# A change to a kernel

A Trainium2 kernel in raw Bass. Each change is traced through the code before it is run; then its result is given, and at the end why.

## The inputs

From the reference program:

~~~python
kernel_name = 'mk_decoder_preln_d2_seqx_r4_6d35db'
~~~

The reference program's inputs, by name, type and shape:

~~~text
x: float32 [16, 256, 256]
ctx_1024: float32 [16, 77, 256]
mask_BxS2_bk1: bool [16, 77]
mask_SxS2_bk1: bool [256, 77]
L0_attn_w_qkv: float32 [256, 768]
L0_attn_b_qkv: float32 [768]
L0_attn_w_out: float32 [256, 256]
L0_attn_b_out: float32 [256]
L0_xattn_Wq: float32 [256, 256]
L0_xattn_bq: float32 [256]
L0_xattn_Wk: float32 [256, 256]
L0_xattn_bk: float32 [256]
L0_xattn_Wv: float32 [256, 256]
L0_xattn_bv: float32 [256]
L0_xattn_Wo: float32 [256, 256]
L0_xattn_bo: float32 [256]
L0_ffn_w1: float32 [8, 256, 512]
L0_ffn_b1: float32 [8, 512]
L0_ffn_w2: float32 [8, 512, 512]
L0_ffn_b2: float32 [8, 512]
L0_ffn_w3: float32 [8, 512, 256]
L0_ffn_b3: float32 [8, 256]
L0_ffn_gate_w: float32 [256, 8]
L0_ffn_gate_b: float32 [8]
L1_attn_Wq: float32 [256, 256]
L1_attn_Wk: float32 [256, 256]
L1_attn_Wv: float32 [256, 256]
L1_attn_Wo: float32 [256, 256]
L1_xattn_Wq: float32 [256, 256]
L1_xattn_bq: float32 [256]
L1_xattn_Wk: float32 [256, 256]
L1_xattn_bk: float32 [256]
L1_xattn_Wv: float32 [256, 256]
L1_xattn_bv: float32 [256]
L1_xattn_Wo: float32 [256, 256]
L1_xattn_bo: float32 [256]
L1_ffn_w_gate: float32 [768, 256]
L1_ffn_w_up: float32 [768, 256]
L1_ffn_w_down: float32 [256, 768]
~~~

## The kernel

This version passes the check below. Parts that the changes do not touch are left out, as marked.

~~~python
import concourse.bass as bass
from concourse import mybir
from contextlib import ExitStack, contextmanager
F32 = mybir.dt.float32
F32R = mybir.dt.float32r
BF16 = mybir.dt.bfloat16
I16 = mybir.dt.int16
U16 = mybir.dt.uint16
U8 = mybir.dt.uint8
I32 = mybir.dt.int32
U32 = mybir.dt.uint32
ALU = mybir.AluOpType
ACT = mybir.ActivationFunctionType
AX = mybir.AxisListType
B, S, D = 16, 256, 256
S2 = 77
S2P = S2 + 1
H = 16
HD = D // H
P = 128
KC = D // P
ST = S // P
TILES = B * ST
EPS = 1e-5
MASKED = -float(2 ** 100)
CTX_TILES = (B * S2 + P - 1) // P
# ... lines 27 to 34 left out
    def sem(name):
        taken.append(nc.alloc_semaphore(f"{phase}_{name}"))
        return taken[-1]
# ... lines 38 to 40 left out
def inverse_deviation(nc, pool, ln, par, chain, n, done):
    nc.gpsimd.tensor_tensor(ln["var_eps"][par][:], ln["mv"][par][:, :, 1], ln["eps"][:], ALU.add).then_inc(chain, 1)
    pool.wait_ge(chain, n + 1)
    nc.gpsimd.tensor_tensor(ln["rstd"][par][:], ln["var_eps"][par][:], ln["half"][:], ALU.pow).then_inc(done, 1)
# ... lines 45 to 47 left out
    ln = {n: [sb(f"{n}{i}", [P, ST] + rest, F32) for i in range(2)]
          for n, rest in (("stats", [6]), ("mv", [2]), ("var_eps", []), ("rstd", []))}
    ln |= {n: sb(n, [P, ST], F32) for n in ("eps", "half")}
# ... lines 51 to 60 left out
def normalise(nc, ln, par, rows, out, normed, b):
    for s in range(ST):
        op = nc.vector.tensor_scalar(out[:, s, :], rows(b, s), ln["mv"][par][:, s, 0:1],
                                     ln["rstd"][par][:, s:s + 1], ALU.subtract, ALU.mult)
    op.then_inc(normed, 1)
# ... lines 66 to 68 left out
MAXW = 72
# ... lines 70 to 72 left out
        self.kind, self.w, self.context, self.masks, self.masks_T = kind, w, context, masks, masks_T
        self.cross = kind in ("cross_pad", "cross_mask")
        self.biased = w["bq"] is not None
# ... lines 76 to 97 left out
R = 32
LOGITS, RANKS = 160, 192
NE, FH = 8, 512
TM = 256
MT = (2 * B * S + NE * (TM - 1)) // TM
# ... lines 103 to 118 left out
        self.weight, self.bias = a["L0_ffn_gate_w"], a["L0_ffn_gate_b"]
# ... lines 120 to 122 left out
        return self.slots_dram[NE * REGION + n * TM:NE * REGION + n * TM + TM, :].rearrange("(s p) d -> p s d", p=P)
# ... lines 124 to 130 stand in the diff
    XN_RING = 4 if route else 1
    tag = layers_in[0].kind
    with ExitStack() as ctx:
        def sb(name, shape, dt):
            return ctx.enter_context(nc.sbuf_tensor(f"{tag}_{name}", shape, dt))
        def pb(name, shape):
            return ctx.enter_context(nc.psum_tensor(f"{tag}_{name}", shape, F32))
        sem = ctx.enter_context(semaphores(nc, tag))
        prob = sb("prob", [P, 2, 2, 2, S + P], F32)
        ln = layernorm_tiles(sb)
        xn = [sb(f"xn{i}", [P, ST, D], F32) for i in range(2)]
# ... lines 142 to 147 left out
        m_cols = sb("m_cols", [P, 2, ST, MAXW], F32R)
        m_rows = sb("m_rows", [P, 2, S], F32R)
        o_aug = sb("o_aug", [P, 4, S], F32)
        recip = sb("recip", [P, ST * H], F32)
        o_tok = sb("o_tok", [P, ST, H, HD], F32)
        oT = sb("oT", [P, KC, S], F32)
        ones_row = sb("ones_row", [1, P], F32)
        bv_wide = sb("bv_wide", [P, KC, P], F32)
# ... lines 156 to 162 left out
            gate_w = sb("gate_w", [P, KC, NE], F32)
            gate_b = sb("gate_b", [P, NE], F32)
# ... lines 165 to 176 left out
        for L in layers_in:
            k = L.kind
            L.wq, L.wk, L.wv, L.wo = (sb(f"{k}_{n}", [P, KC, D], F32) for n in ("wq", "wk", "wv", "wo"))
            L.bq, L.bk, L.bv = (sb(f"{k}_{n}", [P, KC], F32) for n in ("bq", "bk", "bv"))
# ... lines 181 to 192 left out
                L.mask_u8 = sb("mask_u8", [P, ST, S2], U8)
                L.maskT_u8 = sb("maskT_u8", [S2, S], U8)
# ... lines 195 to 197 left out
                L.pad_u8 = sb("pad_u8", [P, B, S2], U8)
                L.padT_u8 = sb("padT_u8", [S2, B], U8)
                L.pad_rows = sb("pad_rows", [P, B, S2P], F32R)
                L.padT = sb("padT", [S2, B], F32)
                L.pad_now = [sb(f"pad_now{i}", [P, S2P], F32R) for i in range(2)]
        ps1 = pb("ps1", [P, 2, 512])
# ... lines 204 to 212 stand in the diff
        bn = sem("bn")
        stat = sem("stat")
        pool_chain = sem("pool_chain")
        scaled_by = sem("scaled_by")
# ... lines 217 to 219 left out
        normed = sem("normed")
        biased = sem("biased")
        ctx_loaded = sem("ctx_loaded")
        ctx_turned = sem("ctx_turned")
        ctx_copied = sem("ctx_copied")
# ... lines 225 to 262 left out
        last_chain = sem("last_chain")
# ... lines 264 to 267 left out
        route_loaded = sem("route_loaded")
        route_filled = sem("route_filled")
# ... lines 270 to 278 left out
        placed = sem("placed")
# ... lines 280 to 286 stand in the diff
        bank = lambda k: misc[:, k, :]
        xT_ps = bank(0).rearrange("p (k t) -> p k t", k=KC)
        q_ps = bank(1).rearrange("p (k t) -> p k t", k=KC)
# ... lines 290 to 295 stand in the diff
            return bank(1)[:, 0:L.ktiles * D].rearrange("p (k h d) -> p (k h) d", k=L.ktiles, d=HD)
        def steps(engine, step):
            done = 0
            for r in range(NL):
                first, turns = B * r + 4, 5
                if merge and r == 0:
                    turns = 4
                if tail and r == NL - 1:
                    first = B * r + 5
# ... lines 305 to 314 left out
        def active(ref, lag):
            return 0 <= ref - lag < N
# ... lines 317 to 326 left out
        def layer_at(ref, lag=0):
            return layers_in[(ref - lag) // B]
# ... lines 329 to 331 left out
        def upto(t, ref, lag, n=1):
# ... lines 333 to 335 left out
        def row_of(i, s):
# ... lines 337 to 344 left out
            return t - (ref // B) * B
# ... lines 346 to 390 stand in the diff
                    sp.dma_start(tail.rows_dram[:, bass.ds(e * ST, ST), :], x_sb[:, bass.ds(e * ST, ST), :])\
                      .then_inc(last_stored[par], 16)
                def step(t, ref):
# ... lines 394 to 399 stand in the diff
                        return
                    nk = layer_at(ref).nk
                    for hf in range(2):
# ... lines 403 to 408 left out
                        elif active(ref, 1):
                            sp.wait_ge(s1_mm, layer_at(ref, 1).groups // 2 * hf + 1)
# ... lines 411 to 423 left out
                if route:
# ... lines 425 to 443 stand in the diff
                    nc.gpsimd.memset(route.ones[:], 1.0)
                    nc.gpsimd.iota(iota_e[:], pattern=[[1, NE]], base=0, channel_multiplier=0,
# ... lines 446 to 448 left out
                    nc.gpsimd.memset(row_before[:], 1.0).then_inc(route_filled, 1)
# ... lines 450 to 493 stand in the diff
                    op.then_inc(biased, 1)
                def gather(t, ref):
# ... lines 496 to 499 left out
                    nc.gpsimd.tensor_copy(got_pos[par][:], merge.pos[:, bass.ds(t * ST, ST), :]).then_inc(got_at, 1)
# ... lines 501 to 519 left out
                def cut(t, ref, qd):
# ... lines 521 to 525 left out
                    if L.kind == "window":
# ... lines 527 to 534 left out
                        for first, width, base in ((R, P, 0), (w1 + 2 * R, P - R, 0)):
                            m = heads[:, :, first:first + width]
                            op = nc.gpsimd.affine_select(out=m, in_=m, compare_op=ALU.is_ge, fill=0.0, base=base,
                                                         pattern=[[0, 4], [-1, width]], channel_multiplier=1)
                        op.then_inc(cut_done, 1)
                    else:
                        for first in (0, P):
                            m = heads[:, :, first:first + P]
                            op = nc.gpsimd.affine_select(out=m, in_=m, compare_op=ALU.is_ge, fill=0.0, base=0,
                                                         pattern=[[0, 4], [1, P]], channel_multiplier=-1)
                        op.then_inc(cut_done, 1)
                def step(t, ref):
                    par = ref % 2
# ... lines 548 to 553 stand in the diff
                            nc.gpsimd.tensor_copy(L.ctx_b[par][:], L.ctxT[:, :, bass.ds(item(t, ref) * S2, S2)])\
                              .then_inc(ctx_ready, 1)
# ... lines 556 to 562 stand in the diff
                        if i == 5 and in_merge(ref, 3):
# ... lines 564 to 583 left out
                    if routing(ref, 7):
# ... lines 585 to 634 stand in the diff
                        op = nc.vector.scalar_tensor_tensor(parts[:, 1, k, 0:nk], psum[:, k, :], bias[:, k:k + 1],
                                                            parts[:, 0, k, 0:nk].bitcast(F32), ALU.add, ALU.subtract)
# ... lines 637 to 745 left out
                def merge_rows(t, ref, n):
# ... lines 747 to 753 left out
                    row = row_of(t, s)
                    weight = merge.gate2[:, bass.ds(t * ST + s, 1), k:k + 1].rearrange("p o k -> p (o k)")
                    nc.vector.scalar_tensor_tensor(row, got[par][:, s, k, :], weight, row, ALU.mult, ALU.add)\
                      .then_inc(merged, 1)
                def stats(t, ref):
                    if merge and ref < B:
                        dve.wait_ge(merged, t * 4 + 4)
# ... lines 761 to 769 stand in the diff
                        if i == 6 and active(ref, 3):
                            dve.wait_ge(o_mm, t - 2)
                            nc.vector.reciprocal(recip[:].unsqueeze(2), o_heads[:, :, HD:HD + 1]).then_inc(recip_done, 1)
# ... lines 773 to 831 left out
                        if i == 6 and active(ref, -1):
                            dve.wait_ge(scaled_by, t + 2)
# ... lines 834 to 851 stand in the diff
            @block.scalar
            def _(act):
# ... lines 854 to 858 left out
                def max_rows(t, lag, hf):
                    act.wait_ge(m_mm, (t - lag) * 2 + hf + 1)
                    nc.scalar.activation(m_rows[0:MAXW, hf, :], bank(0)[0:MAXW, 0:S], ACT.Copy).then_inc(m_ev, 1)
                def exponentials(t, ref, i):
# ... lines 863 to 876 left out
                    if L.kind == "cross_pad":
                        gate(act, act_passed)
                        pad = L.padT[:, bass.ds(item(c, ref - 2), 1)]
# ... lines 880 to 887 stand in the diff
                    if k == 0 and active(ref, 0):
# ... lines 889 to 898 left out
                    out = row_of(e, k) if tail else rowsT[:, k, :]
# ... lines 900 to 905 stand in the diff
                        if i == 5 and routing(ref, 6):
# ... lines 907 to 913 left out
                        if i == 7 and active(ref, 3):
                            act.wait_ge(oT_mm, t - 2)
                            nc.scalar.activation(oT[:], xT_ps, ACT.Copy).then_inc(oT_ev, 1)
                        if active(ref, 2):
                            exponentials(t, ref, i)
                        if i == 0 and active(ref, 0):
                            act.wait_ge(xT_mm, t + 1)
                            nc.scalar.activation(xT[:], xT_ps, ACT.Copy).then_inc(xT_ev, 1)
                        if i == 0 and active(ref, 3):
# ... lines 923 to 925 left out
                            nc.scalar.activation(o_aug[:].rearrange("p i t -> p (i t)"),
                                                 pso[:].rearrange("p i t -> p (i t)"), ACT.Copy).then_inc(o_ev, 1)
# ... lines 928 to 934 left out
                            keep_turned(t, ref, 0)
# ... lines 936 to 970 stand in the diff
                        return
# ... lines 972 to 1070 left out
                def max_out(t, lag, hf):
                    pe.wait_ge(m_lo, (t - lag) * 2 + hf + 1)
                    for s in range(ST):
                        op = nc.tensor.transpose(bank(0)[0:MAXW, s * P:s * P + P], m_cols[:, hf, s, :].bitcast(F32), ident[:])
                    op.then_inc(m_mm, 1)
# ... lines 1076 to 1081 stand in the diff
                        if active(ref, 2):
                            shifted(t, ref, i)
                        if i in (5, 7) and active(ref, 2):
                            pv(t, ref, 2, i // 2 - 1)
                        if i == 0 and active(ref, 0):
                            pe.wait_ge(normed, t + 1)
# ... lines 1088 to 1189 left out
                        if i == 7 and active(ref, 3):
                            O = layer_at(ref, 3)
                            pe.wait_ge(oT_ev, t - 2)
                            for s in range(ST):
                                for k in range(KC):
# ... lines 1195 to 1206 stand in the diff
RING = 3
# ... lines 1208 to 1215 left out
def experts(nc, a, ident, ffn, route):
    with ExitStack() as ctx:
        def sb(name, shape, dt):
            return ctx.enter_context(nc.sbuf_tensor(f"moe_{name}", shape, dt))
        sem = ctx.enter_context(semaphores(nc, "moe"))
        tile_expert = sb("tile_expert", [P, MT], I32)
        tile_row = sb("tile_row", [P, MT], I32)
        base = sb("base", [P, NE], F32)
# ... lines 1224 to 1226 left out
        with ExitStack() as inner:
            def isb(name, shape, dt):
                return inner.enter_context(nc.sbuf_tensor(f"moe_{name}", shape, dt))
# ... lines 1230 to 1235 left out
            row = isb("row", [P, MT], F32)
            end_row = isb("end_row", [P, NE], I32)
            total_ps = inner.enter_context(nc.psum_tensor("moe_total_ps", [P, 512], F32))
            consts, counted, dchain, ends, zeroed = (sem(n) for n in ("consts", "counted", "dchain", "ends", "zeroed"))
# ... lines 1240 to 1283 left out
        with ExitStack() as inner:
            def isb(name, shape, dt):
                return inner.enter_context(nc.sbuf_tensor(f"moe_{name}", shape, dt))
            def ipb(name, banks):
                return inner.enter_context(nc.psum_tensor(f"moe_{name}", [P, banks, 512], F32))
# ... lines 1289 to 1498 left out
        sem = ctx.enter_context(semaphores(nc, "ffn"))
# ... lines 1500 to 1794 left out
def program(nc, a, out):
    with ExitStack() as top:
        ident = top.enter_context(nc.sbuf_tensor("ident", [P, P], F32))
        setup = top.enter_context(nc.semaphore("setup"))
# ... lines 1799 to 1801 left out
        with nc.Block() as block:
            @block.gpsimd
            def _(pool):
                nc.gpsimd.memset(ident[:], 0.0).then_inc(setup, 1)
                pool.wait_ge(setup, 1)
                nc.gpsimd.affine_select(out=ident[:], in_=ident[:], compare_op=ALU.not_equal, fill=1.0, base=0,
                                        pattern=[[-1, P]], channel_multiplier=1).then_inc(setup, 1)
        x_sb = top.enter_context(nc.sbuf_tensor("x_sb", [P, TILES, D], F32))
        x_peak = top.enter_context(nc.sbuf_tensor("x_peak", [P, B], F32))
        ffn = FfnWeights(nc, top)
        layers(nc, a, ident, x_sb, x_flat, ffn, Tail(x_dram.rearrange("(t p) d -> p t d", p=P), x_peak))
        quantised_ffn(nc, x_sb, ident, ffn, x_peak, x_dram, out_flat)
# ... lines 1814 to 1820 stand in the diff
        selects = ctx.enter_context(nc.sbuf_tensor("selects", [P, 5, P], F32R))
        eye = ctx.enter_context(nc.sbuf_tensor("eye", [P, 2, P], BF16))
        picked = ctx.enter_context(nc.sbuf_tensor("picked", [P, 5], F32))
        picked2 = ctx.enter_context(nc.sbuf_tensor("picked2", [P, 4], F32))
        filled, turned = (ctx.enter_context(nc.semaphore(n)) for n in ("filled", "picked_done"))
        x_view = x_flat.rearrange("(t p) d -> p t d", p=P)
# ... lines 1827 to 1840 stand in the diff
                for i in range(2):
                    op = nc.gpsimd.memset(v_aug[i][:, :, :, HD:HD + 1], 1.0)
# ... lines 1843 to 1850 stand in the diff
                        nc.vector.tensor_copy(eye[part, half, 64 * half:64 * half + 64], ident[part, part])
                nc.vector.tensor_tensor(picked[:, 0:4], ident[:, 0:4], ident[:, 4:8], ALU.add)
                nc.vector.tensor_tensor(picked2[:], ident[:, 64:68], ident[:, 68:72], ALU.add)
                nc.vector.tensor_tensor(picked[:, 4:5], ident[:, 0:1], ident[:, 64:65], ALU.add).then_inc(turned, 1)
                dve.wait_ge(turned, 1)
                nc.vector.tensor_tensor(picked[:, 0:4], picked[:, 0:4], picked2[:], ALU.add).then_inc(turned, 1)
# ... lines 1857 to 1859 left out
                nc.vector.tensor_copy(selects[:, 4, :], picked[:, 4:5].to_broadcast([P, P])).then_inc(turned, 1)
        names = {"wq": "Wq", "wk": "Wk", "wv": "Wv", "wo": "Wo", "bq": "bq", "bk": "bk", "bv": "bv", "bo": "bo"}
        def layer(kind):
# ... lines 1863 to 1871 left out
            context = a["ctx_1024"].rearrange("b s d -> (b s) d") if mask else None
# ... lines 1873 to 1879 stand in the diff
    lead = w.shape[:-1]
    return w.reshape(*lead, KC, 2, 4, HD).swapaxes(-1, -2).reshape(*lead, D)
def value_order(w):
    tail = w.shape[1:]
    return w.reshape(2, 2, 2, 2, HD, *tail).swapaxes(1, 2).reshape(D, *tail)
def pack(inputs):
# ... lines 1886 to 1888 left out
    cols = lambda b: b.reshape(NE, FB, P).transpose(0, 2, 1)
# ... lines 1890 to 1896 left out
        part = slice(i * D, i * D + D)
# ... lines 1898 to 1901 left out
    for of, biased in (("L0_xattn", True), ("L1_attn", False), ("L1_xattn", True)):
# ... lines 1903 to 1924 left out
~~~

## The check

Each version is built for the chip and then run in the instruction-level simulator with its race detector on. The run must end, and the outputs must be finite and agree with the reference within bounds. A version can fail by a data race, a semaphore race, a deadlock, NaN or inf, wrong values, a read of memory that it has not written, or a refusal by the build. The simulator fills memory that was never written with NaN and refuses most reads of bytes that still belong to an earlier tile.

## Change 1, to the kernel above

~~~diff
--- before.py
+++ after.py
@@ -124,7 +124,7 @@
 class Tail:
     def __init__(self, rows_dram, peak):
         self.rows_dram, self.peak = rows_dram, peak
-def attention(nc, layers_in, x_sb, q_pair, k_pair, v_aug, ident, selects, eye, merge=None, tail=None, route=None):
+def attention(nc, layers_in, x_sb, q_pair, k_pair, v_aug, ident, selects, eye, merge=None, tail=None, route=None, load=None):
     NL = len(layers_in)
     N = NL * B
     STEPS = N + (7 if route else 5 if tail else 3)
@@ -204,9 +204,12 @@
         ps2 = pb("ps2", [P, 2, 512])
         pso = pb("pso", [P, 2, 512])
         misc = pb("misc", [P, 2, 512])
-        loaded = sem("loaded")
+        loaded = [sem(f"loaded{i}") for i in range(NL)]
+        begun = sem("begun")
+        masks_set = sem("masks_set")
+        widened = sem("widened")
         consts = sem("consts")
-        scaled = sem("scaled")
+        scaled = [sem(f"scaled{i}") for i in range(NL)]
         halved = sem("halved")
         bias_mm = sem("bias_mm")
         bias_done = sem("bias_done")
@@ -280,7 +283,7 @@
         noted = sem("noted")
         sent = [sem(f"sent{i}") for i in range(XN_RING)]
         last_stored = [sem(f"last_stored{i}") for i in range(2)]
-        n_load = sum(4 + (4 if L.biased else 0) + {"cross_mask": 2, "cross_pad": 3}.get(L.kind, 0) for L in layers_in)
+        n_load = [4 + (4 if L.biased else 0) + {"cross_mask": 2, "cross_pad": 3}.get(L.kind, 0) for L in layers_in]
         n_half = sum({"cross_mask": 4}.get(L.kind, 0) for L in layers_in)
         crosses = [L for L in layers_in if L.cross]
         with_bias = [L for L in layers_in if L.biased]
@@ -290,6 +293,8 @@
         o_heads = misc[:, :, :].rearrange("p s (h d) -> p (s h) d", d=VW)
         rows_of = (slice(0, 64), slice(64, 128))
         STACK_DMAS = 8
+        CTX_COPIES = (CTX_TILES + 1) // 2 * len(crosses)
+        ctx_ps = lambda n: (ps2[:, 0, :], ps2[:, 1, :], pso[:, 1, :])[n % 3].rearrange("p (k t) -> p k t", k=KC)
         def k_ps(L):
             return bank(0)[:, 0:KC * L.nk].rearrange("p (k t) -> p k t", k=KC)
         def v_ps(L):
@@ -346,45 +351,52 @@
         with nc.Block() as block:
             @block.sync
             def _(sp):
-                if route:
-                    with nc.allow_non_contiguous_dma(reason="eight columns"):
-                        sp.dma_start(gate_w[:], route.weight.rearrange("(k p) e -> p k e", p=P)).then_inc(route_loaded, 16)
-                        sp.dma_start(gate_b[:], route.bias.rearrange("(o e) -> o e", o=1).to_broadcast([P, NE]))\
-                          .then_inc(route_loaded, 16)
-                    sp.wait_ge(route_filled, 1)
+                def load_layer(r):
+                    L, w = layers_in[r], layers_in[r].w
+                    for name, tile in (("wq", L.wq), ("wk", L.wk), ("wv", L.wv), ("wo", L.wo)):
+                        sp.dma_start(tile[:], w[name].rearrange("(k p) n -> p k n", p=P)).then_inc(loaded[r], 16)
+                        if L.biased and name != "wo":
+                            bias = {"wq": L.bq, "wk": L.bk, "wv": L.bv}[name]
+                            with nc.allow_non_contiguous_dma(reason="a bias a partition"):
+                                sp.dma_start(bias[:], w["b" + name[1]].rearrange("(k p) -> p k", p=P)).then_inc(loaded[r], 16)
+                    if L.biased:
+                        sp.dma_start(L.bo[:], w["bo"].rearrange("(o n) -> o n", o=1)).then_inc(loaded[r], 16)
+                    if L.kind == "cross_mask":
+                        sp.dma_start(L.mask_u8[:], L.masks.rearrange("(s p) k -> p s k", p=P)).then_inc(loaded[r], 16)
+                        sp.dma_start(L.maskT_u8[:], L.masks_T).then_inc(loaded[r], 16)
+                    if L.kind == "cross_pad":
+                        flat = L.masks.rearrange("b k -> (b k)").rearrange("(o n) -> o n", o=1)
+                        for row in (0, 64):
+                            sp.dma_start(L.pad_u8[row:row + 1].rearrange("p b k -> p (b k)"), flat).then_inc(loaded[r], 16)
+                        sp.dma_start(L.padT_u8[:], L.masks_T).then_inc(loaded[r], 16)
+                load_layer(0)
                 for L in crosses:
                     whole = CTX_TILES - 1
                     sp.dma_start(L.ctx_rows[:, 0:whole, :],
                                  L.context[0:whole * P, :].rearrange("(t p) d -> p t d", p=P)).then_inc(ctx_loaded, 16)
                     sp.dma_start(L.ctx_rows[0:B * S2 - whole * P, whole, :], L.context[whole * P:B * S2, :])\
                       .then_inc(ctx_loaded, 16)
-                for L in layers_in:
-                    w = L.w
-                    for name, tile in (("wq", L.wq), ("wk", L.wk), ("wv", L.wv), ("wo", L.wo)):
-                        sp.dma_start(tile[:], w[name].rearrange("(k p) n -> p k n", p=P)).then_inc(loaded, 16)
-                    if L.biased:
-                        for name, tile in (("bq", L.bq), ("bk", L.bk), ("bv", L.bv)):
-                            with nc.allow_non_contiguous_dma(reason="a bias a partition"):
-                                sp.dma_start(tile[:], w[name].rearrange("(k p) -> p k", p=P)).then_inc(loaded, 16)
-                        sp.dma_start(L.bo[:], w["bo"].rearrange("(o n) -> o n", o=1)).then_inc(loaded, 16)
-                    if L.kind == "cross_mask":
-                        sp.dma_start(L.mask_u8[:], L.masks.rearrange("(s p) k -> p s k", p=P)).then_inc(loaded, 16)
-                        sp.dma_start(L.maskT_u8[:], L.masks_T).then_inc(loaded, 16)
-                    if L.kind == "cross_pad":
-                        flat = L.masks.rearrange("b k -> (b k)").rearrange("(o n) -> o n", o=1)
-                        for row in (0, 64):
-                            sp.dma_start(L.pad_u8[row:row + 1].rearrange("p b k -> p (b k)"), flat).then_inc(loaded, 16)
-                        sp.dma_start(L.padT_u8[:], L.masks_T).then_inc(loaded, 16)
-                if n_half:
-                    sp.wait_ge(consts, 1)
-                    sp.wait_ge(scaled, 1)
-                for L in layers_in:
-                    if L.mask_key is None:
-                        continue
-                    nat = L.mask_nat[-1][:]
-                    for part in rows_of:
-                        for half in range(2):
-                            sp.dma_start(L.mask_key[part, half, :], nat[rows_of[half], :]).then_inc(halved, 16)
+                for r in range(1, NL):
+                    load_layer(r)
+                if load:
+                    x_view, _, x_loaded = load
+                    for n in range(1, 4):
+                        quarter = slice(n * TILES // 4, (n + 1) * TILES // 4)
+                        sp.dma_start(x_sb[:, quarter, :], x_view[:, quarter, :]).then_inc(x_loaded, 16)
+                if route:
+                    with nc.allow_non_contiguous_dma(reason="eight columns"):
+                        sp.dma_start(gate_w[:], route.weight.rearrange("(k p) e -> p k e", p=P)).then_inc(route_loaded, 16)
+                        sp.dma_start(gate_b[:], route.bias.rearrange("(o e) -> o e", o=1).to_broadcast([P, NE]))\
+                          .then_inc(route_loaded, 16)
+                def halve_masks():
+                    for r, L in enumerate(layers_in):
+                        if L.mask_key is None:
+                            continue
+                        sp.wait_ge(scaled[r], 1)
+                        nat = L.mask_nat[-1][:]
+                        for part in rows_of:
+                            for half in range(2):
+                                sp.dma_start(L.mask_key[part, half, :], nat[rows_of[half], :]).then_inc(halved, 16)
                 def store(t, ref):
                     e, par = tail_item(t, 4), ref % 2
                     sp.wait_ge(added, t - 3)
@@ -394,6 +406,10 @@
                     par = ref % 2
                     if tail and in_tail(ref, 4):
                         store(t, ref)
+                    if ref == 2 and n_half:
+                        halve_masks()
+                    if route and ref == B - 2:
+                        sp.wait_ge(route_filled, 1)
                     if route and B - 2 <= ref < B - 2 + SPARE:
                         sp.dma_start(route.spare(ref - (B - 2)), route.zeros[:]).then_inc(spare_zeroed, 16)
                     if not active(ref, 0):
@@ -425,19 +441,53 @@
                     sp.wait_ge(spare_zeroed, 16 * SPARE)
             @block.gpsimd
             def _(pool):
-                nc.gpsimd.memset(ones_row[:], 1.0)
-                nc.gpsimd.memset(m_cols[:].bitcast(F32), 0.0)
-                nc.gpsimd.memset(m_rows[:].bitcast(F32), 0.0)
+                nc.gpsimd.memset(ln["eps"][:], EPS)
+                nc.gpsimd.memset(ln["half"][:], -0.5).then_inc(pool_chain, 1)
                 for L in layers_in:
                     if not L.biased:
                         nc.gpsimd.memset(L.bq[:], 0.0)
                         nc.gpsimd.memset(L.bk[:], 0.0)
-                    if L.mask_nat is not None:
-                        for m in L.mask_nat:
-                            nc.gpsimd.memset(m[:], 0.0)
-                    if L.kind == "cross_pad":
-                        nc.gpsimd.memset(L.pad_rows[:].bitcast(F32), 0.0)
-                if route:
+                pool.wait_ge(pool_chain, 1)
+                pool.sem_inc(begun, 1)
+                def constants():
+                    nc.gpsimd.memset(ones_row[:], 1.0)
+                    nc.gpsimd.memset(m_cols[:].bitcast(F32), 0.0)
+                    nc.gpsimd.memset(m_rows[:].bitcast(F32), 0.0)
+                    for L in layers_in:
+                        if L.mask_nat is not None:
+                            for m in L.mask_nat:
+                                nc.gpsimd.memset(m[:], 0.0)
+                        if L.kind == "cross_pad":
+                            nc.gpsimd.memset(L.pad_rows[:].bitcast(F32), 0.0)
+                    if tail or route:
+                        nc.gpsimd.memset(last_ln["eps"][:], EPS)
+                    op = nc.gpsimd.memset(last_ln["half"][:], -0.5)
+                    op.then_inc(last_chain, 1)
+                    pool.wait_ge(last_chain, 1)
+                    selected = 0
+                    for L in layers_in:
+                        if L.kind == "window":
+                            w1 = P + R
+                            for first, off in ((0, 0), (w1, R)):
+                                m = L.mask_nat[0][:, first:first + w1]
+                                nc.gpsimd.affine_select(out=m, in_=m, compare_op=ALU.is_ge, fill=MASKED,
+                                                        base=R - off, pattern=[[1, w1]], channel_multiplier=-1)\
+                                  .then_inc(masks_set, 1)
+                                selected += 1
+                                pool.wait_ge(masks_set, selected)
+                                nc.gpsimd.affine_select(out=m, in_=m, compare_op=ALU.is_ge, fill=MASKED,
+                                                        base=R + off, pattern=[[-1, w1]], channel_multiplier=1)\
+                                  .then_inc(masks_set, 1)
+                                selected += 1
+                        if L.kind == "causal":
+                            for m, sign in zip(L.mask_nat, (1,)):
+                                nc.gpsimd.affine_select(out=m[:, P:3 * P], in_=m[:, P:3 * P], compare_op=ALU.is_ge, fill=MASKED,
+                                                        base=0, pattern=[[0, 2], [-sign, P]], channel_multiplier=sign)\
+                                  .then_inc(masks_set, 1)
+                                selected += 1
+                    pool.wait_ge(masks_set, selected)
+                    pool.sem_inc(consts, 1)
+                def route_constants():
                     pool.sem_inc(noted, 1)
                     pool.sem_inc(rank_read, 1)
                     nc.gpsimd.memset(route.zeros[:], 0.0)
@@ -450,44 +500,14 @@
                     pool.wait_ge(route_filled, 1)
                     nc.gpsimd.affine_select(out=row_before[:], in_=row_before[:], compare_op=ALU.is_gt, fill=0.0, base=0,
                                             pattern=[[1, P]], channel_multiplier=-1).then_inc(route_filled, 1)
-                if tail or route:
-                    nc.gpsimd.memset(last_ln["eps"][:], EPS)
-                    nc.gpsimd.memset(last_ln["half"][:], -0.5).then_inc(last_chain, 1)
-                    pool.wait_ge(last_chain, 1)
-                nc.gpsimd.memset(ln["eps"][:], EPS)
-                nc.gpsimd.memset(ln["half"][:], -0.5).then_inc(pool_chain, 1)
-                pool.wait_ge(pool_chain, 1)
-                selected = 0
-                for L in layers_in:
-                    if L.kind == "window":
-                        w1 = P + R
-                        for first, off in ((0, 0), (w1, R)):
-                            m = L.mask_nat[0][:, first:first + w1]
-                            nc.gpsimd.affine_select(out=m, in_=m, compare_op=ALU.is_ge, fill=MASKED,
-                                                    base=R - off, pattern=[[1, w1]], channel_multiplier=-1)\
-                              .then_inc(pool_chain, 1)
-                            selected += 1
-                            pool.wait_ge(pool_chain, 1 + selected)
-                            nc.gpsimd.affine_select(out=m, in_=m, compare_op=ALU.is_ge, fill=MASKED,
-                                                    base=R + off, pattern=[[-1, w1]], channel_multiplier=1)\
-                              .then_inc(pool_chain, 1)
-                            selected += 1
-                    if L.kind == "causal":
-                        for m, sign in zip(L.mask_nat, (1,)):
-                            nc.gpsimd.affine_select(out=m[:, P:3 * P], in_=m[:, P:3 * P], compare_op=ALU.is_ge, fill=MASKED,
-                                                    base=0, pattern=[[0, 2], [-sign, P]], channel_multiplier=sign)\
-                              .then_inc(pool_chain, 1)
-                            selected += 1
-                pool.wait_ge(pool_chain, 1 + selected)
-                pool.sem_inc(consts, 1)
                 def layernorm(t, ref):
                     pool.wait_ge(stat, t + 1)
-                    inverse_deviation(nc, pool, ln, ref % 2, pool_chain, 1 + selected + t, scaled_by)
+                    inverse_deviation(nc, pool, ln, ref % 2, pool_chain, 1 + t, scaled_by)
                 def add_bias(t, ref):
+                    L = layer_at(ref)
                     pool.wait_ge(normed, t + 1)
-                    pool.wait_ge(bias_done, len(with_bias))
+                    pool.wait_ge(bias_done, with_bias.index(L) + 1)
                     gate(pool, pool_passed)
-                    L = layer_at(ref)
                     row = in_x(t, ref)
                     for s in range(ST):
                         op = nc.gpsimd.tensor_tensor(row(t, s), row(t, s), L.out_bias[:], ALU.add)
@@ -548,6 +568,9 @@
                     if active(ref, 0):
                         L = layer_at(ref)
                         if L.cross:
+                            if ref == B:
+                                pool.wait_ge(ctx_copied, CTX_COPIES)
+                                pool.wait_ge(scaled[1], 1)
                             if ref >= 2:
                                 pool.wait_ge(v_mm, t - 1)
                                 gate(pool, pool_passed)
@@ -556,7 +579,7 @@
                     for i in range(PAIRS_H):
                         if i % 2 and active(ref, 2) and layer_at(ref, 2).cut:
                             cut(t, ref, i // 2)
-                        if i == 1 and active(ref, 0) and layer_at(ref).biased:
+                        if i == (4 if ref == 0 else 1) and active(ref, 0) and layer_at(ref).biased:
                             add_bias(t, ref)
                         if i == 3 and active(ref, -1):
                             layernorm(t + 1, ref + 1)
@@ -585,50 +608,46 @@
                         scatter(t, ref)
                 if merge:
                     gather(0, 0)
+                else:
+                    layernorm(0, 0)
+                constants()
+                if route:
+                    route_constants()
+                if merge:
+                    layernorm(0, 0)
                     gather(1, 1)
-                layernorm(0, 0)
-                if merge:
                     gather(2, 2)
-                if crosses:
-                    pool.wait_ge(ctx_copied, CTX_TILES * len(crosses))
                 steps(pool, step)
                 if route:
                     for r in range(XN_RING):
                         pool.wait_ge(sent[r], 64 * (B // XN_RING))
             @block.vector
             def _(dve):
-                n = 0
-                for L in crosses:
-                    for t in range(CTX_TILES):
-                        cols = min(P, B * S2 - t * P)
-                        n += 1
-                        dve.wait_ge(ctx_turned, n)
-                        nc.vector.tensor_copy(L.ctxT[:, :, t * P:t * P + cols],
-                                              ps1[:, t % 2, 0:KC * P].rearrange("p (k t) -> p k t", k=KC)[:, :, 0:cols])\
-                          .then_inc(ctx_copied, 1)
-                dve.wait_ge(loaded, 16 * n_load)
-                dve.wait_ge(consts, 1)
-                for L in layers_in:
-                    nc.vector.tensor_scalar(L.wq[:], L.wq[:], HD ** -0.5, None, ALU.mult)
+                def scale_layer(r):
+                    L = layers_in[r]
+                    dve.wait_ge(loaded[r], 16 * n_load[r])
+                    op = nc.vector.tensor_scalar(L.wq[:], L.wq[:], HD ** -0.5, None, ALU.mult)
                     if L.biased:
-                        nc.vector.tensor_scalar(L.bq[:], L.bq[:], HD ** -0.5, None, ALU.mult)
+                        op = nc.vector.tensor_scalar(L.bq[:], L.bq[:], HD ** -0.5, None, ALU.mult)
                     if L.kind == "cross_mask":
                         nc.vector.tensor_scalar(L.mask_nat[0][:].rearrange("p (s k) -> p s k", s=ST)[:, :, 0:S2],
                                                 L.mask_u8[:], -1.0, -MASKED, ALU.add, ALU.mult)
-                        nc.vector.tensor_scalar(L.mask_nat[1][0:S2, :], L.maskT_u8[:], -1.0, -MASKED, ALU.add, ALU.mult)
+                        op = nc.vector.tensor_scalar(L.mask_nat[1][0:S2, :], L.maskT_u8[:], -1.0, -MASKED, ALU.add, ALU.mult)
                     if L.kind == "cross_pad":
                         for row in (0, 64):
                             nc.vector.tensor_scalar(L.pad_rows[row:row + 1, :, 0:S2], L.pad_u8[row:row + 1],
                                                     -1.0, -MASKED, ALU.add, ALU.mult)
-                        nc.vector.tensor_scalar(L.padT[:], L.padT_u8[:], -1.0, -MASKED, ALU.add, ALU.mult)
-                nc.vector.memset(recip[:], 0.0).then_inc(scaled, 1)
-                dve.wait_ge(scaled, 1)
-                for n, L in enumerate(with_bias):
-                    if n:
-                        dve.wait_ge(bias_mm, n)
-                    nc.vector.tensor_copy(bv_wide[:], L.bv[:].unsqueeze(2).to_broadcast([P, KC, P])).then_inc(scaled, 1)
-                    dve.wait_ge(bias_mm, n + 1)
-                    nc.vector.tensor_copy(L.out_bias[:], bank(n)[:, 0:D]).then_inc(bias_done, 1)
+                        op = nc.vector.tensor_scalar(L.padT[:], L.padT_u8[:], -1.0, -MASKED, ALU.add, ALU.mult)
+                    op.then_inc(scaled[r], 1)
+                def widen(r):
+                    L = layers_in[r]
+                    if L.biased:
+                        n = with_bias.index(L)
+                        if n:
+                            dve.wait_ge(bias_mm, n)
+                        nc.vector.tensor_copy(bv_wide[:], L.bv[:].unsqueeze(2).to_broadcast([P, KC, P])).then_inc(widened, 1)
+                        dve.wait_ge(bias_mm, n + 1)
+                        nc.vector.tensor_copy(L.out_bias[:], pso[:, r, 0:D]).then_inc(bias_done, 1)
                 def low_part(parts, psum, bias, high, done, t, nk):
                     dve.wait_ge(high, t + 1)
                     for k in range(KC):
@@ -761,9 +780,16 @@
                         gate(dve, dve_passed)
                     if ref >= B:
                         dve.wait_ge(added, t - B + 1)
+                    if load and ref in (0, 4):
+                        dve.wait_ge(load[2] if ref else load[1], 48 if ref else 16)
                     statistics(nc, dve, ln, ref % 2, in_x(t, ref), bn, dve_passed, stat, t)
                 def step(t, ref):
                     par = ref % 2
+                    if ref == B:
+                        dve.wait_ge(scaled[1], 1)
+                        if route:
+                            dve.wait_ge(route_loaded, 32)
+                            dve.wait_ge(route_filled, 2)
                     if active(ref, 2):
                         split_max(t, ref, 2, 1)
                     for i in range(PAIRS_H):
@@ -834,18 +860,25 @@
                             if ref >= 1:
                                 dve.wait_ge(xT_mm, t)
                             normalise(nc, ln, 1 - par, in_x(t + 1, ref + 1), xn[1 - par], normed, t + 1)
+                        if i == 5 and ref < NL:
+                            widen(ref)
+                    if ref == 0:
+                        dve.wait_ge(consts, 1)
+                        for r in range(1, NL):
+                            scale_layer(r)
+                nc.vector.memset(recip[:], 0.0)
                 if merge:
+                    scale_layer(0)
                     for n in range(4):
                         merge_rows(0, 0, n)
-                if route:
-                    dve.wait_ge(route_loaded, 32)
-                    dve.wait_ge(route_filled, 2)
                 stats(0, 0)
+                if not merge:
+                    scale_layer(0)
+                dve.wait_ge(scaled_by, 1)
+                normalise(nc, ln, 0, row_of, xn[0], normed, 0)
                 if merge:
                     for n in range(4):
                         merge_rows(1, 1, n)
-                dve.wait_ge(scaled_by, 1)
-                normalise(nc, ln, 0, row_of, xn[0], normed, 0)
                 steps(dve, step)
                 if not (tail or route):
                     add_output(STEPS, STEPS, 4)
@@ -880,8 +913,15 @@
                         nc.scalar.activation(out, src, ACT.Exp, bias=pad).then_inc(expd, 1)
                     else:
                         nc.scalar.activation(out, src, ACT.Exp).then_inc(expd, 1)
-                act.wait_ge(scaled, 1)
-                act.wait_ge(consts, 1)
+                def copy_context():
+                    n = 0
+                    for L in crosses:
+                        for first in range(0, CTX_TILES, 2):
+                            cols = min(2 * P, B * S2 - first * P)
+                            n += 1
+                            act.wait_ge(ctx_turned, n)
+                            nc.scalar.activation(L.ctxT[:, :, first * P:first * P + cols],
+                                                 ctx_ps(n - 1)[:, :, 0:cols], ACT.Copy).then_inc(ctx_copied, 1)
                 def keep_turned(t, ref, k):
                     e, par = tail_item(t, 5), (ref - 5) % 2
                     act.wait_ge(last_mm, e * 2 + k + 1)
@@ -900,6 +940,13 @@
                     nc.scalar.activation(out, bank(k)[:, S:2 * S], ACT.Copy).then_inc(last_ev, 1)
                 def step(t, ref):
                     par = ref % 2
+                    if ref == 0:
+                        act.wait_ge(begun, 1)
+                        act.wait_ge(scaled[0], 1)
+                    if ref == 1:
+                        act.wait_ge(consts, 1)
+                    if ref == B:
+                        act.wait_ge(scaled[1], 1)
                     for i in range(PAIRS_H):
                         if i == 5 and in_tail(ref, 5):
                             keep_turned(t, ref, 1)
@@ -936,35 +983,35 @@
                         if i == 2 and active(ref, 0):
                             L = layer_at(ref)
                             high_part(k_parts[par], k_ps(L), L.bk, k_mm, k_hi, t, L.nk)
+                    if ref == 0:
+                        copy_context()
                 steps(act, step)
             @block.tensor
             def _(pe):
-                n = 0
-                for L in crosses:
-                    if n == 0:
+                def turn_context():
+                    n = 0
+                    for L in crosses:
                         pe.wait_ge(ctx_loaded, 32 * len(crosses))
-                    for t in range(CTX_TILES):
-                        cols = min(P, B * S2 - t * P)
-                        if n >= 2:
-                            pe.wait_ge(ctx_copied, n - 1)
+                        for first in range(0, CTX_TILES, 2):
+                            if n >= 3:
+                                pe.wait_ge(ctx_copied, n - 2)
+                            for t in (first, first + 1):
+                                cols = min(P, B * S2 - t * P)
+                                for k in range(KC):
+                                    op = nc.tensor.transpose(ctx_ps(n)[:, k, (t - first) * P:(t - first) * P + cols],
+                                                             L.ctx_rows[0:cols, t, k * P:k * P + P], ident[0:cols, 0:cols])
+                            op.then_inc(ctx_turned, 1)
+                            n += 1
+                def bias_product(r):
+                    L = layers_in[r]
+                    if L.biased:
+                        pe.wait_ge(consts, 1)
+                        pe.wait_ge(widened, with_bias.index(L) + 1)
+                        if r:
+                            pe.wait_ge(ctx_copied, CTX_COPIES)
                         for k in range(KC):
-                            op = nc.tensor.transpose(ps1[:, t % 2, k * P:k * P + cols],
-                                                     L.ctx_rows[0:cols, t, k * P:k * P + P], ident[0:cols, 0:cols])
-                        op.then_inc(ctx_turned, 1)
-                        n += 1
-                if n:
-                    pe.wait_ge(ctx_copied, n)
-                pe.wait_ge(scaled, 1)
-                pe.wait_ge(consts, 1)
-                for n, L in enumerate(with_bias):
-                    pe.wait_ge(scaled, n + 2)
-                    for k in range(KC):
-                        nc.tensor.matmul(bank(n)[:, 0:D], bv_wide[:, k, :], L.wo[:, k, :], start=(k == 0), stop=False)
-                    nc.tensor.matmul(bank(n)[:, 0:D], ones_row[:], L.bo[:], start=False, stop=True).then_inc(bias_mm, 1)
-                if with_bias:
-                    pe.wait_ge(bias_done, len(with_bias))
-                if n_half:
-                    pe.wait_ge(halved, 16 * n_half)
+                            nc.tensor.matmul(pso[:, r, 0:D], bv_wide[:, k, :], L.wo[:, k, :], start=(k == 0), stop=False)
+                        nc.tensor.matmul(pso[:, r, 0:D], ones_row[:], L.bo[:], start=False, stop=True).then_inc(bias_mm, 1)
                 def scores(t, ref, i):
                     L = layer_at(ref, 1)
                     if i % L.pairs:
@@ -1076,6 +1123,19 @@
                 def step(t, ref):
                     par = ref % 2
                     L = layer_at(ref) if active(ref, 0) else None
+                    if ref == 0:
+                        pe.wait_ge(scaled[0], 1)
+                    if ref == 2:
+                        pe.wait_ge(bias_done, len(with_bias))
+                        if crosses:
+                            pe.wait_ge(ctx_copied, CTX_COPIES)
+                    if ref == B:
+                        pe.wait_ge(scaled[1], 1)
+                        if n_half:
+                            pe.wait_ge(halved, 16 * n_half)
+                        if route:
+                            pe.wait_ge(route_loaded, 32)
+                            pe.wait_ge(route_filled, 2)
                     for i in range(PAIRS_H):
                         if active(ref, 1):
                             scores(t, ref, i)
@@ -1195,12 +1255,13 @@
                                     op = nc.tensor.matmul(bank(1)[:, s * D:s * D + D], oT[:, k, s * P:s * P + P],
                                                           O.wo[:, k, :], start=(k == 0), stop=(k == KC - 1))
                             op.then_inc(proj_mm, 1)
+                        if i == 5 and ref < NL:
+                            bias_product(ref)
+                    if ref == 0:
+                        turn_context()
                 def ctx_upto(t, ref):
                     r = ref // B
                     return t + 1 - B * sum(not L.cross for L in layers_in[0:r])
-                if route:
-                    pe.wait_ge(route_loaded, 32)
-                    pe.wait_ge(route_filled, 2)
                 steps(pe, step)
 FB = FH // P
 TS = TM // P
@@ -1814,7 +1875,7 @@
 def layers(nc, a, ident, x_sb, x_flat, ffn, tail):
     with ExitStack() as ctx:
         route = Route(nc, ctx, a, ffn.turned)
-        x_loaded = ctx.enter_context(nc.semaphore("x_loaded"))
+        x_first, x_loaded = (ctx.enter_context(nc.semaphore(n)) for n in ("x_first", "x_loaded"))
         q_pair = [ctx.enter_context(nc.sbuf_tensor(f"q_pair{i}", [P, PAIRS_H, S], F32R)) for i in range(2)]
         k_pair = [ctx.enter_context(nc.sbuf_tensor(f"k_pair{i}", [P, PAIRS_H, S], F32R)) for i in range(2)]
         v_aug = [ctx.enter_context(nc.sbuf_tensor(f"v_aug{i}", [P, ST, H, VW], F32)) for i in range(2)]
@@ -1827,14 +1888,10 @@
         with nc.Block() as block:
             @block.sync
             def _(sp):
-                for n in range(4):
-                    tiles = slice(n * TILES // 4, (n + 1) * TILES // 4)
-                    sp.dma_start(x_sb[:, tiles, :], x_view[:, tiles, :]).then_inc(x_loaded, 16)
-                sp.wait_ge(x_loaded, 64)
+                sp.dma_start(x_sb[:, 0:TILES // 4, :], x_view[:, 0:TILES // 4, :]).then_inc(x_first, 16)
             @block.gpsimd
             def _(pool):
                 for i in range(2):
-                    nc.gpsimd.memset(q_pair[i][:].bitcast(F32), 0.0)
                     nc.gpsimd.memset(v_aug[i][:], 0.0)
                 nc.gpsimd.memset(eye[:], 0.0).then_inc(filled, 1)
                 pool.wait_ge(filled, 1)
@@ -1843,8 +1900,6 @@
                 op.then_inc(filled, 1)
             @block.vector
             def _(dve):
-                for i in range(2):
-                    nc.vector.memset(k_pair[i][:].bitcast(F32), 0.0)
                 dve.wait_ge(filled, 1)
                 for half in range(2):
                     for part in (slice(0, 64), slice(64, 128)):
@@ -1873,7 +1928,7 @@
             return Layer(kind, w, context, a[mask] if mask else None, a[f"{mask}_T"] if mask else None)
         def attend(*kinds, **ends):
             attention(nc, [layer(k) for k in kinds], x_sb, q_pair, k_pair, v_aug, ident, selects, eye, **ends)
-        attend("window", "cross_pad", route=route)
+        attend("window", "cross_pad", route=route, load=(x_view, x_first, x_loaded))
         experts(nc, a, ident, ffn, route)
         attend("causal", "cross_mask", merge=route, tail=tail)
 def score_order(w):
~~~

### Trace

1. The hunks in order.
- `attention` gains `load`.
- `loaded` and `scaled` become one semaphore per layer. `begun`, `masks_set` and `widened` are new.
- `n_load` becomes a list. `CTX_COPIES` and `ctx_ps` are new, over `ps2` banks 0 and 1 and `pso` bank 1.
- SP: layer 0 loads first, then context, layer 1, x quarters and gate. Mask halving moves to `ref == 2`; the `route_filled` wait moves to `B - 2`.
- Pool: eps, half and the bias memsets come first, then `constants()` and `route_constants()`. `layernorm` counts from `1 + t`. `add_bias` waits per layer.
- Vector: `scale_layer` and `widen`; x waits in `stats`.
- Scalar: `copy_context`, waits at refs 0, 1 and B.
- Tensor: `turn_context`, `bias_product` into `pso[:, r]`, waits at refs 0, 2 and B.
- `layers`: `x_first`; the `q_pair` and `k_pair` memsets are removed.

2. x loading. TILES = 32, so the first quarter is tiles 0 to 7, items 0 to 3. `stats(0,0)` waits `load[1]` (x_first) at 16. The other three DMAs give `x_loaded` 48, and `stats` waits for 48 at ref 4. That is every increment of the semaphore, so no partial count can satisfy it. `steps` has `first = B*r + 4`, so stats for ref 4 is called from static step 3. Normalise follows on the same engine, and Pool's `add_bias` waits `normed`. Closed for the printed readers.

3. Load counts. An unbiased layer issues 4 DMAs. A biased one adds 3 biases and `bo`, making 8. `cross_mask` adds 2, and `cross_pad` adds 2 rows plus `padT_u8`, making 3. These match `n_load[r]`, and `dve.wait_ge(loaded[r], 16 * n_load[r])` is the full total per semaphore.

4. Pool chain. The half memset brings `pool_chain` to 1. `inverse_deviation` with n = 1 + t waits t + 2. At t = 0 the add makes 2; at t = 1 it makes 3. At t = 31 it is 33. Mask increments are now on `masks_set`: the first select gives 1, wait 1, second gives 2, the third select wait 3, the fourth gives 4. The final wait is 4 for the window and 1 for causal. Both calls have tail or route, so `last_ln` exists for the memset. Closed.

5. Does `begun` cover the bias memsets? Memsets of `L.bq` and `L.bk` stand after the half memset that increments `pool_chain`, and `pool.sem_inc(begun, 1)` follows only a wait on that earlier increment. The Trainium skill's PSUM page says a sequencer increment is not a completion signal, so `begun` alone is insufficient. The reader behind `begun` is ACT's `high_part`, which waits `q_mm` or `k_mm`. Those need `xT`, which needs `normed`, then `scaled_by`, given by a Pool `pow` issued after the memsets. GPSIMD is FIFO per core, and a core serves its own partitions. In the merge call, `constants()` with its `last_chain` and `masks_set` completion waits also comes before `layernorm(0, 0)`. The chain through `scaled_by` closes what `begun` leaves open.

6. Are the masks ordered before PE's first scores at ref 1? In the merge call causal is unbiased, so `bias_product(0)` has no `consts` wait, and the one for r = 1 comes only at i = 5. But Pool runs `constants()` before `layernorm(0, 0)`, and PE waits `normed, t + 1` at ref 0; the order follows through `scaled_by`. In the route call `layernorm` precedes `constants`, and there a biased window layer makes PE wait `consts` at step 0, i = 5. The full list of biased layers is left out, but the new `4 if ref == 0` position matters only for a biased layer 0 at its first item, which fits a biased window. ACT waits `consts` at ref 1, and DVE at the end of step 0.

7. Deadlock through the bias at step 0? DVE i = 5 issues the `bv_wide` copy, then waits `bias_mm` 1. PE i = 5 needs `consts` and `widened` 1. Pool reaches `consts` after `layernorm(0,0)`, which needs only `stat` 1, given before steps. Pool then runs `layernorm(1,1)` at i = 3, and `add_bias(0)` at i = 4 waits `bias_done` 1, which DVE gives at i = 5. DVE's `scaled_by` wait for t + 2 stands at i = 6, after that. Had `add_bias` remained at i = 1, Pool would have stopped before layernorm, but DVE could still give the bias at i = 5. No cycle in the printed lines. Evacuation waits within steps 0 and 1 are left out.

8. Bias at step 1, route call. `widen(1)` waits `bias_mm` 1, copies, and gives `widened` 2. PE waits 2 and `ctx_copied` 5, then writes `pso[:, 1]`. In the merge call index 0 gives `widened` 1, `bias_mm` 1, still bank r = 1, and both sides use `pso[:, r, 0:D]`. `L.wo` and `L.bo` of layer 1 are loaded because DVE ran `scale_layer(1)` at the end of step 0 before widening. PE waits for all of `bias_done` at ref 2, before `pv` writes `pso`.

9. Context turning. CTX_TILES = (1232 + 127) // 128 = 10, so copies n = 0..4 cover firsts 0, 2, 4, 6, 8. The last has cols = min(256, 208) = 208, being 128 + 80. The view is 2 × 256 fp32, one bank. n = 3 reuses bank 0 and waits `ctx_copied` 1; n = 4 reuses bank 1 and waits 2. Only n = 2 uses `pso` bank 1. ACT copies after `ctx_turned` n. DVE may read `pso` bank 0 for `widen(0)` meanwhile, another bank, so no collision.

10. Does step 1 touch `ps2` before the copies end? PE waits `ctx_copied` at step 1 only in `bias_product(1)` at i = 5, and at ref 2. `scores` at lag 1 is left out; the first pass signals `s1_mm`, and `shifted` at lag 2 is the second pass. A first pass in `ps1` alone would be safe; the bank is not printed, so this remains a small risk. Pool's first `ctxT` read at ref B waits all copies and `scaled[1]`.

11. Mask halving. SP waits `scaled[1]` at ref 2; DVE gives it at the end of step 0 after `consts`, so both the zeroed rows and the scaled rows of `mask_nat[1]` are final. Four DMAs give 64 = 16 × `n_half`, waited by PE at ref B. The loads of layer 1 were issued before SP's steps, so SP does not wait on its own later work.

12. Route. SP waits `route_filled` 1 before zero stores at ref 14, past the loop of refs 4..13. DVE and PE wait 2 and `route_loaded` 32 at ref 16; routing lags come later. `noted` and `rank_read` are incremented before Pool's steps.

13. Merge start. Pool: gather 0, constants, layernorm 0, gathers 1 and 2. DVE: layer scale, merge 0, stats, scaled_by wait, normalise, merge 1. Stats 0 needs only `merged` 4, so layernorm 0 does not need gather 1. No cycle.

14. Removed memsets of `q_pair` and `k_pair`. Are all rows written? Two heads a pair of 16 channels, with four stacked hi/lo parts, give 2 × 64 = 128 rows, and `STACK_DMAS = 8` fits four parts for each of q and k. The DMA destinations are left out, so this is consistent but not proven. For cross layers the key columns run to `nk`. An uncovered row would be a read of memory that it has not written, yet no printed line shows one.

15. Weighing. Every printed count and chain closes. The riskiest new access is PE's context transposes into `ps2` and `pso[:, 1]`, closed by `pe.wait_ge(ctx_copied, CTX_COPIES)` before the bias product and at ref 2. What remains open includes the unprinted pair coverage, the bank of the first score pass and the evacuation waits. The forecast is a pass.

Verdict before the run: it passes the check (chance of passing: 77 in 100).

### Result

The version passed the check. It also gave the right result on a Trainium2 chip.

## Why change 1 passed

A near version failed with a semaphore race:

~~~text
SemaphoreRace: SP (I-134) increments semaphore 101:x_loaded from 16 to 32 and is not ordered after DVE (I-1831)'s wait for it >= 16, which can be met by SP (I-72) (incremented it to 16) and also by this update: on hardware the wait may pass after either.
~~~

From that version to this one (the hunks that bear on the fault; 2 others are left out):

~~~diff
--- before.py
+++ after.py
@@ -380,5 +380,5 @@
                     load_layer(r)
                 if load:
-                    x_view, x_loaded = load
+                    x_view, _, x_loaded = load
                     for n in range(1, 4):
                         quarter = slice(n * TILES // 4, (n + 1) * TILES // 4)
@@ -782,5 +782,5 @@
                         dve.wait_ge(added, t - B + 1)
                     if load and ref in (0, 4):
-                        dve.wait_ge(load[1], 64 if ref else 16)
+                        dve.wait_ge(load[2] if ref else load[1], 48 if ref else 16)
                     statistics(nc, dve, ln, ref % 2, in_x(t, ref), bn, dve_passed, stat, t)
                 def step(t, ref):
@@ -1874,5 +1876,5 @@
     with ExitStack() as ctx:
         route = Route(nc, ctx, a, ffn.turned)
-        x_loaded = ctx.enter_context(nc.semaphore("x_loaded"))
+        x_first, x_loaded = (ctx.enter_context(nc.semaphore(n)) for n in ("x_first", "x_loaded"))
         q_pair = [ctx.enter_context(nc.sbuf_tensor(f"q_pair{i}", [P, PAIRS_H, S], F32R)) for i in range(2)]
         k_pair = [ctx.enter_context(nc.sbuf_tensor(f"k_pair{i}", [P, PAIRS_H, S], F32R)) for i in range(2)]
@@ -1887,5 +1889,5 @@
             @block.sync
             def _(sp):
-                sp.dma_start(x_sb[:, 0:TILES // 4, :], x_view[:, 0:TILES // 4, :]).then_inc(x_loaded, 16)
+                sp.dma_start(x_sb[:, 0:TILES // 4, :], x_view[:, 0:TILES // 4, :]).then_inc(x_first, 16)
             @block.gpsimd
             def _(pool):
@@ -1927,5 +1929,5 @@
         def attend(*kinds, **ends):
             attention(nc, [layer(k) for k in kinds], x_sb, q_pair, k_pair, v_aug, ident, selects, eye, **ends)
-        attend("window", "cross_pad", route=route, load=(x_view, x_loaded))
+        attend("window", "cross_pad", route=route, load=(x_view, x_first, x_loaded))
         experts(nc, a, ident, ffn, route)
         attend("causal", "cross_mask", merge=route, tail=tail)
~~~

The split of the x load was the easiest place to break. Quarter 0 is now sent by `sp.dma_start(x_sb[:, 0:TILES // 4, :], ...)` with `.then_inc(x_first, 16)`. The other three quarters, issued inside `attention`, increment `x_loaded`. `stats` waits with `dve.wait_ge(load[2] if ref else load[1], 48 if ref else 16)`. Each wait therefore asks for everything its semaphore ever receives: one DMA gives 16, three give 48. No other increment can stand in for the one awaited.

The near version put all four DMAs on `x_loaded` and waited 16 at ref 0 and 64 at ref 4. Its message names that pair: SP (I-134) raises `x_loaded` from 16 to 32 without being ordered after the wait of DVE (I-1831) for 16, which SP (I-72) was meant to meet. The rule comes from the message. The DMA page of the Trainium skill gives the chip's side: DMAs in flight that share a semaphore can fill a count before the first has landed, because each engine posts its own +1.

Two further hunks between the near version and this one are left out above. The message names only `x_loaded`, and what those hunks do was not run alone.

The trace in hindsight. The forecast was right. Step 2 decided it: every wait on the x semaphores takes their full total. Step 9 covers the banks of the context copies and step 8 the wait for `CTX_COPIES`.

Step 7 is right that with `add_bias` at i = 1 "Pool would have stopped before layernorm, but DVE could still give the bias at i = 5": DVE's `scaled_by` wait stands at i = 6, after `widen(0)`.

Steps 6, 10 and 14 rested on left-out lines: the list of biased layers, the bank of the first score pass, and the rows that the pair DMAs write. The pass settles the last two for the simulator, since its race detector was on and a read of an unwritten row would fail the run; the chip run gave the right result too.

To carry over. When one batch of DMAs is split so that a consumer can start after the first, check that every wait asks for the full total of its semaphore, or that later increments are ordered after the partial wait or after the increments that it counts.
